# A change to a kernel

A Trainium2 kernel in raw Bass. Each change is traced through the code before it is run; then its result is given, and at the end why.

## The inputs

From the reference program:

~~~python
kernel_name = 'mk_conv_attn_hybrid_d2_conv_nchw512_r4_4478a4'
~~~

The reference program's inputs, by name, type and shape:

~~~text
x: float32 [2, 128, 16, 16]
L0_conv_log_A: float32 [16]
L0_conv_dt_w: float32 [16]
L0_conv_dt_b: float32 []
L0_conv_ln_w: float32 [16, 16]
L0_conv_ln_b: float32 [16, 16]
L1_attn_w_qkv: float32 [384, 128]
L1_attn_w_out: float32 [128, 128]
L1_attn_b_out: float32 [128]
~~~

## The kernel

This version passes the check below. Parts that the changes do not touch are left out, as marked.

~~~python
import math
from contextlib import ExitStack
import concourse.bass as bass
from concourse import mybir
F32 = mybir.dt.float32
F16 = mybir.dt.float16
BF16 = mybir.dt.bfloat16
U32 = mybir.dt.uint32
I32 = mybir.dt.int32
ALU = mybir.AluOpType
ACT = mybir.ActivationFunctionType
AX_X = mybir.AxisListType.X
P = 128
B, C, HW = 2, 128, 256
D = 16
HALVES = HW // P
NT = B * HALVES
ROWS = P // D
GROUP = C // 32
HEADS, HD = 8, 16
HG = 4
NG = B * HEADS // HG
VW = 32
EPS = 1e-5
DECAY = -math.log(0.9)
# ... lines 26 to 33 stand in the diff
            return ctx.enter_context(nc.sbuf_tensor(name, shape, dt))
        def sem(name):
            return ctx.enter_context(nc.semaphore(name))
        x_sb = sb("x_sb", [P, B, HW])
        wqkv_sb = sb("wqkv_sb", [P, 3, P])
        wout_sb = sb("wout_sb", [P, P])
        wout_pad = sb("wout_pad", [P, 2, HG, VW])
        params = sb("params", [5, P])
# ... lines 42 to 48 stand in the diff
        exp_loga = sb("exp_loga", [P, D])
        ident = sb("ident", [P, P])
        ident16 = sb("ident16", [P, P], F16)
# ... lines 52 to 57 stand in the diff
        cmv = sb("cmv", [P, B, 3])
        gmv = sb("gmv", [P, B, 3])
        negvar = sb("negvar", [P, B])
        rs_in = sb("rs_in", [P, 2, B])
        rs_ln = sb("rs_ln", [P, 2, B])
# ... lines 63 to 65 left out
        xh = sb("xh", [P, B, HW])
        y0 = sb("y0", [P, B, HW])
        xn = sb("xn", [P, NT, C])
# ... lines 69 to 75 left out
        hs = sb("hs", [P, NT, C])
        t1 = sb("t1", [P, NT, C])
        t1b = sb("t1b", [P, NT, C])
        tst = sb("tst", [P, NT, 6])
        tmv = sb("tmv", [P, NT, 2])
        tln = sb("tln", [P, NT])
# ... lines 82 to 94 stand in the diff
        on = sb("on", [P, NG, HW // VW, VW])
        oT = sb("oT", [P, NG, HW])
        t2 = sb("t2", [P, NT, C])
        fst = sb("fst", [P, NT, 6])
        fmv = sb("fmv", [P, NT, 2])
        fln = sb("fln", [P, NT])
        frs = sb("frs", [P, NT])
        xf = sb("xf", [P, NT, C])
        t3 = sb("t3", [P, NT, C])
        mark = sb("mark", [P, NT])
        is_shl = sb("is_shl", [P, NT])
        sgn = sb("sgn", [P, NT])
        either = sb("either", [P, NT])
        twos = sb("twos", [P, NT])
        cand = sb("cand", [P, NT, 3, D])
        first = sb("first", [P, NT, 3], I32)
        idx = sb("idx", [P, NT, 3], U32)
        val = sb("val", [P, NT], U32)
        amt = sb("amt", [P, NT], U32)
        shifted = sb("shifted", [P, NT], U32)
        nib = sb("nib", [P, NT, 2], U32)
        eq = sb("eq", [P, NT, 2, D])
        warm = sb("warm", [P, 512], BF16)
        y_sb = sb("y_sb", [P, B, HW])
        ps = ctx.enter_context(nc.psum_tensor("ps", [P, 8, 512], F32))
        xhT_ps, aT_ps, y0T_ps = ps[:, 0:2, 0:HW], ps[:, 2:6:2, 0:HW], ps[:, 3:6:2, 0:HW]
        w_ps = ps[:, 6, :]
# ... lines 122 to 140 stand in the diff
        s_gst, s_gps, s_rsin, s_rs = sem("gstats"), sem("gavg_done"), sem("rs_in"), sem("rs_ready")
        s_y0c, s_xh, s_y0 = sem("y0_coefs"), sem("xh_ready"), sem("y0_ready")
        s_xhT, s_y0T, s_pcolT, s_wTp = sem("xhT_done"), sem("y0T_done"), sem("pcolT_done"), sem("wT_done")
        s_pcol, s_dtw, s_wT, s_ela = sem("pcol_ready"), sem("dtw_ready"), sem("wT_ready"), sem("expA_ready")
        s_xnv, s_xna, s_z = sem("xn_dve"), sem("xn_act"), sem("z_done")
        s_warm = sem("warm_ready")
        s_scan, s_tst = sem("scan_done"), sem("tstats_ready")
# ... lines 148 to 158 stand in the diff
        s_proj, s_t2 = sem("proj_done"), sem("t2_ready")
        s_xf, s_t2xf, s_add = sem("xf_ready"), sem("t2_plus_xf"), sem("first_window_added")
        s_t1b, s_fmv, s_frs = sem("t1b_ready"), sem("fvar_ready"), sem("frs_ready")
# ... lines 162 to 174 stand in the diff
            sp.dma_start(x_sb[:], xv).then_inc(s_x, 16)
            sp.dma_start(wqkv_sb[:], w_qkv.rearrange("(k p) h -> p k h", p=P)).then_inc(s_wqkv, 16)
            sp.dma_start(wout_sb[:], w_out).then_inc(s_wout, 16)
            yv = out.rearrange("b c h w -> c b (h w)")
            for b in range(B):
# ... lines 180 to 183 left out
        def _(pool):
            given = {}
            def link(*many, s=s_pool):
                for ins in many:
                    given[s] = given.get(s, 0) + 1
                    ins.then_inc(s, 1)
                pool.wait_ge(s, given[s])
            link(pool.memset(ident[:], 0.0))
            link(pool.memset(group_avg[:], 1.0 / GROUP))
            link(pool.memset(row_mask[:], 1.0))
            link(pool.affine_select(out=ident[:], in_=ident[:], compare_op=ALU.not_equal, fill=1.0, base=0,
                               pattern=[[-1, P]], channel_multiplier=1), s=s_ident)
            gv = group_avg[:].rearrange("p (g i) -> p g i", i=GROUP)
            link(pool.affine_select(out=gv, in_=gv, compare_op=ALU.is_ge, fill=0.0, base=0,
                                    pattern=[[-GROUP, P // GROUP], [0, GROUP]], channel_multiplier=1))
            link(pool.affine_select(out=gv, in_=gv, compare_op=ALU.is_ge, fill=0.0, base=GROUP - 1,
                               pattern=[[GROUP, P // GROUP], [0, GROUP]], channel_multiplier=-1), s=s_gavg)
            link(pool.affine_select(out=row_mask[:], in_=row_mask[:], compare_op=ALU.is_ge, fill=0.0, base=0,
                                    pattern=[[-D, ROWS]], channel_multiplier=1))
            link(pool.affine_select(out=row_mask[:], in_=row_mask[:], compare_op=ALU.is_ge, fill=0.0, base=D - 1,
# ... lines 204 to 227 stand in the diff
                      allow_small_or_imprecise_dtypes=True), s=s_consts)
            pool.wait_ge(s_bc, 48)
            for b in range(B):
                pool.wait_ge(s_t1, b + 1)
                for t in tiles(b):
                    pool.tensor_tensor(t1b[:, t, :], t1[:, t, :], bout_bc[:], ALU.add).then_inc(s_t1b, 1)
            for g in range(NG - 1):
                pool.wait_ge(s_rsum, g + 1)
                pool.tensor_tensor(on[:, g, :, :], pvq[:, g, :, :],
                                   rsum[:, g, :].unsqueeze(2).broadcast_to([P, HW // VW, VW]), ALU.mult)\
                    .then_inc(s_on, 1)
            for t in range(NT):
                pool.wait_ge(s_xf, t + 1)
                pool.tensor_tensor(t3[:, t, :], t2[:, t, :], xf[:, t, :], ALU.add).then_inc(s_t2xf, 1)
        @block.scalar
        def _(act):
# ... lines 244 to 249 left out
            act.dma_start(params[4:5, :].rearrange("p (r d) -> p r d", d=D),
                          dt_w.rearrange("(a r d) -> a r d", a=1, r=1).broadcast_to([1, ROWS, D]))\
               .then_inc(s_params, 16)
            act.dma_start(loga_bc[:], log_A.rearrange("(a d) -> a d", a=1).broadcast_to([P, D])).then_inc(s_bc, 16)
            act.dma_start(dtb_bc[:], dt_b.broadcast_to([P, 1])).then_inc(s_bc, 16)
            act.dma_start(bout_bc[:], b_out.rearrange("(a d) -> a d", a=1).broadcast_to([P, P])).then_inc(s_bc, 16)
            steps = [0]
            def link(ins):
                steps[0] += 1
                ins.then_inc(s_act, 1)
                act.wait_ge(s_act, steps[0])
# ... lines 261 to 264 left out
            def y0_part(b):
                act.activation(y0[:, b, :], x_sb[:, b, :], ACT.Identity, bias=neg_ms[:, b:b + 1],
# ... lines 267 to 270 left out
            for h in range(HALVES):
                act.activation(xn[:, HALVES + h, :], xhT_ps[:, 1, P * h:P * (h + 1)], ACT.Identity,
                               bias=pcol[:, 2 + h:3 + h], scale=pcol[:, h:h + 1]).then_inc(s_xna, 1)
            act.wait_ge(s_bc, 48)
            act.activation(exp_loga[:], loga_bc[:], ACT.Exp).then_inc(s_ela, 1)
            for b in range(B):
                act.wait_ge(s_z, b + 1)
                act.activation(sp_abs[:, b, :], z_ps[b], ACT.Abs, bias=dtb_bc[:]).then_inc(s_abs, 1)
                act.wait_ge(s_abs, b + 1)
                link(act.activation(sp_exp[:, b, :], sp_abs[:, b, :], ACT.Exp, scale=-1.0))
                act.activation(sp_ln[:, b, :], sp_exp[:, b, :], ACT.Ln, bias=1.0).then_inc(s_spl, 1)
                if b == 0:
                    y0_part(1)
                act.wait_ge(s_spa, b + 1)
# ... lines 285 to 295 stand in the diff
                act.activation(trs[:, 2 * b:2 * b + 2], tln[:, 2 * b:2 * b + 2], ACT.Exp, scale=-0.5)\
# ... lines 297 to 320 stand in the diff
                act.activation(frs[:, 2 * b:2 * b + 2], fln[:, 2 * b:2 * b + 2], ACT.Exp, scale=-0.5)\
                   .then_inc(s_frs, 1)
            def exponentials(c):
                act.wait_ge(s_s2, c + 1)
# ... lines 325 to 350 stand in the diff
                exponentials(2 * g + 1)
            token_scale(1)
            act.wait_ge(s_yT, HALVES)
            act.copy(y_sb[:, 0, :].rearrange("p (t c) -> p t c", c=P), y_ps[0]).then_inc(s_y[0], 1)
            act.wait_ge(s_yT, HALVES + 1)
            act.copy(y_sb[:, 1, 0:P], y_ps[1][:, 0, :]).then_inc(s_y[1], 1)
        @block.vector
        def _(dve):
            steps = [0]
            def link(*many):
                for ins in many:
                    steps[0] += 1
# ... lines 363 to 368 stand in the diff
            for b in range(B):
                dve.scalar_tensor_tensor(cmv[:, b, 2:3], cmv[:, b, 0:1], cmv[:, b, 0:1], cmv[:, b, 1:2],
                                         ALU.mult, ALU.add).then_inc(s_gst, 1)
            dve.wait_ge(s_gps, 1)
            link(dve.tensor_copy(gmv[:], g_ps))
            link(*[dve.scalar_tensor_tensor(negvar[:, b:b + 1], gmv[:, b, 0:1], gmv[:, b, 0:1], gmv[:, b, 2:3],
                                            ALU.mult, ALU.subtract) for b in range(B)])
            link(dve.tensor_scalar(rs_in[:, 0, :], negvar[:], -1.0, EPS, ALU.mult, ALU.add))
            dve.scalar_tensor_tensor(rs_in[:, 1, :], rs_in[:, 0, :], EPS, cmv[:, :, 1], ALU.mult, ALU.add)\
# ... lines 378 to 382 left out
            dve.tensor_scalar(dtw_blocks[:], row_mask[:], pcol[:, 4:5], None, ALU.mult).then_inc(s_dtw, 1)
            dve.wait_ge(s_rs, 1)
            for b in range(B):
                dve.tensor_scalar(xh[:, b, :], x_sb[:, b, :], cmv[:, b, 0:1], rs[:, 1, b:b + 1],
                                  ALU.subtract, ALU.mult).then_inc(s_xh, 1)
                if b == 0:
                    dve.tensor_scalar(one_s[:], rs[:, 0, :], 1.0, None, ALU.add).then_inc(s_y0c, 1)
                    dve.scalar_tensor_tensor(neg_ms[:], gmv[:, :, 0], -1.0, rs[:, 0, :], ALU.mult, ALU.mult)\
                       .then_inc(s_y0c, 1)
            dve.wait_ge(s_xhT, 1)
            for h in range(HALVES):
                dve.tensor_scalar(xn[:, h, :], xhT_ps[:, 0, P * h:P * (h + 1)], pcol[:, h:h + 1], pcol[:, 2 + h:3 + h],
                                  ALU.mult, ALU.add).then_inc(s_xnv, 1)
            dve.wait_ge(s_bc, 48)
            for b in range(B):
                dve.wait_ge(s_abs, b + 1)
                link(dve.tensor_scalar(sp_relu[:, b, :], z_ps[b], dtb_bc[:], 0.0, ALU.add, ALU.max))
                dve.wait_ge(s_spl, b + 1)
                link(dve.tensor_tensor(sp_sum[:, b, :], sp_relu[:, b, :], sp_ln[:, b, :], ALU.add))
                dve.wait_ge(s_ela, 1)
                dve.tensor_tensor(sp_a[:, b, :], sp_sum[:, b, :], exp_loga[:], ALU.mult).then_inc(s_spa, 1)
            def scan(b):
                dve.wait_ge(s_aT, b + 1)
                dve.wait_ge(s_xna if b else s_xnv, 2)
                for t in tiles(b):
                    dve.tensor_tensor_scan(hs[:, t, :], aT_ps[:, b, P * (t % 2):P * (t % 2 + 1)], xn[:, t, :], 0.0,
                                           ALU.mult, ALU.add).then_inc(s_scan, 1)
            def add_y0(b):
                dve.wait_ge(s_y0T, b + 1)
                dve.wait_ge(s_scan, 2 * b + 2)
                dve.tensor_tensor(t1[:, 2 * b:2 * b + 2, :], y0T_ps[:, b, :].rearrange("p (t c) -> p t c", c=C),
                                  hs[:, 2 * b:2 * b + 2, :], ALU.add).then_inc(s_t1, 1)
                dve.wait_ge(s_t1, b + 1)
                for t in tiles(b):
                    dve.bn_stats(tst[:, t, :], t1[:, t, :]).then_inc(s_tst, 1)
            def aggregate(b):
                for t in tiles(b):
                    dve.wait_ge(s_tst, t + 1)
                    dve.bn_aggr(tmv[:, t, :], tst[:, t, :]).then_inc(s_tmv, 1)
            def norm_tokens(b):
                dve.wait_ge(s_trs, b + 1)
                dve.wait_ge(s_tmv, 2 * b + 2)
                for t in tiles(b):
                    dve.tensor_scalar(xt[:, t, :], t1[:, t, :], tmv[:, t, 0:1], trs[:, t:t + 1],
                                      ALU.subtract, ALU.mult).then_inc(s_xt, 1)
            scan(0)
            add_y0(0)
            aggregate(0)
            scan(1)
            norm_tokens(0)
# ... lines 433 to 455 stand in the diff
            def normalise(g):
                dve.wait_ge(s_rsum, g + 1)
                dve.tensor_tensor(on[:, g, :, :], pvq[:, g, :, :],
                                  rsum[:, g, :].unsqueeze(2).broadcast_to([P, HW // VW, VW]), ALU.mult)\
                   .then_inc(s_on, 1)
# ... lines 461 to 463 left out
            def residual(b):
                dve.wait_ge(s_proj, b + 1)
                dve.wait_ge(s_t1b, 2 * b + 2)
                dve.tensor_tensor(t2[:, 2 * b:2 * b + 2, :], proj_ps[b],
                                  t1b[:, 2 * b:2 * b + 2, :], ALU.add).then_inc(s_t2, 1)
            def token_stats(b):
                dve.wait_ge(s_t2, b + 1)
                link(*[dve.bn_stats(fst[:, t, :], t2[:, t, :]) for t in tiles(b)])
                for t in tiles(b):
                    dve.bn_aggr(fmv[:, t, :], fst[:, t, :]).then_inc(s_fmv, 1)
            def token_norm(b):
                dve.wait_ge(s_frs, b + 1)
                dve.wait_ge(s_fmv, 2 * b + 2)
                for t in tiles(b):
                    dve.tensor_scalar(xf[:, t, :], t2[:, t, :], fmv[:, t, 0:1], frs[:, t:t + 1],
                                      ALU.subtract, ALU.mult).then_inc(s_xf, 1)
            def find_channels(b):
                ts = slice(HALVES * b, HALVES * (b + 1))
                dve.wait_ge(s_xf, HALVES * (b + 1))
                link(*[dve.scalar_tensor_tensor(cand[:, ts, k, :], xf[:, ts, LO + WIN * k:LO + WIN * k + D], 0.5,
                                                index_less_16[:].unsqueeze(1).broadcast_to([P, HALVES, D]),
                                                ALU.is_gt, ALU.mult) for k in range(3)],
                     dve.tensor_scalar(is_shl[:, ts], xf[:, ts, SHL], 0.5, None, ALU.is_gt),
                     dve.tensor_scalar(mark[:, ts], xf[:, ts, 0], 0.5, 2.0, ALU.is_gt, ALU.mult))
                link(dve.tensor_reduce(first[:, ts, :], cand[:, ts, :, :], AX_X, ALU.min),
                     dve.scalar_tensor_tensor(either[:, ts], xf[:, ts, SHR], 0.5, is_shl[:, ts], ALU.is_gt, ALU.max),
                     dve.tensor_scalar(sgn[:, ts], is_shl[:, ts], 2.0, -1.0, ALU.mult, ALU.add))
                link(dve.tensor_scalar(idx[:, ts, :], first[:, ts, :].bitcast(U32), 15, None, ALU.bitwise_and),
                     dve.tensor_tensor(twos[:, ts], either[:, ts], mark[:, ts], ALU.mult))
            def look_up(b):
                ts = slice(HALVES * b, HALVES * (b + 1))
                link(*[dve.tensor_scalar(amt[:, t:t + 1], idx[:, t, 2:3], sgn[:, t:t + 1], 16.0, ALU.mult, ALU.add)
                       for t in tiles(b)],
                     dve.scalar_tensor_tensor(val[:, ts], idx[:, ts, 1], 16.0, idx[:, ts, 0], ALU.mult, ALU.add))
# ... lines 498 to 500 left out
                link(dve.tensor_tensor(eq[:, ts, :, :],
                                       iota_i[:].unsqueeze(1).unsqueeze(1).broadcast_to([P, HALVES, 2, D]),
                                       nib[:, ts, :].unsqueeze(3).broadcast_to([P, HALVES, 2, D]), ALU.is_equal))
            def add_outputs(b):
                dve.wait_ge(s_t2xf, HALVES * (b + 1))
                for k in range(2):
                    for t in tiles(b):
                        if k == 1:
                            dve.wait_ge(s_add, t + 1)
                        window = t3[:, t, OUT_LO + WIN * k:OUT_LO + WIN * k + D]
# ... lines 511 to 548 stand in the diff
            invert(0)
# ... lines 550 to 556 stand in the diff
            largest(14)
# ... lines 558 to 564 stand in the diff
            find_channels(0)
            by_query(2)
            invert(2)
            look_up(0)
            by_dim(2)
# ... lines 570 to 580 left out
            dve.wait_ge(s_yT, NT)
            dve.tensor_copy(y_sb[:, 1, P:HW], y_ps[1][:, 1, :]).then_inc(s_y[1], 1)
        @block.tensor
        def _(pe):
# ... lines 585 to 587 left out
            pe.wait_ge(s_ident, 1)
            pe.wait_ge(s_params, 48)
            pe.transpose(pcol_ps, params[:], ident[0:5, 0:5]).then_inc(s_pcolT, 1)
            pe.wait_ge(s_wqkv, 16)
            for k in range(3):
                last = pe.transpose(w_ps[:, P * k:P * (k + 1)], wqkv_sb[:, k, :], ident[:])
            last.then_inc(s_wTp, 1)
            def keep_warm(n, bank=0):
                for _ in range(n):
                    pe.matmul(ps[:, bank, :], warm[:, 0:P], warm[:], start=True, stop=True)
            for b in range(B):
                pe.wait_ge(s_xh, b + 1)
                for h in range(HALVES):
                    last = pe.transpose(xhT_ps[:, b, P * h:P * (h + 1)], xh[:, b, P * h:P * (h + 1)],
                                        ident[:])
                last.then_inc(s_xhT, 1)
            pe.wait_ge(s_dtw, 1)
            for b, s_xn in enumerate((s_xnv, s_xna)):
                for h in range(HALVES):
                    pe.wait_ge(s_xn, h + 1 if b == 0 else HALVES)
                    last = pe.matmul(z_ps[b][:, ROWS * h:ROWS * (h + 1)], xn[:, 2 * b + h, :], dtw_blocks[:],
                                     start=True, stop=True)
                last.then_inc(s_z, 1)
            for b in range(B):
                pe.wait_ge(s_y0, b + 1)
                for h in range(HALVES):
                    last = pe.transpose(y0T_ps[:, b, P * h:P * (h + 1)], y0[:, b, P * h:P * (h + 1)],
                                        ident[:])
                last.then_inc(s_y0T, 1)
            def decays_by_token(b):
                pe.wait_ge(s_dec, b + 1)
                for h in range(HALVES):
                    last = pe.transpose(aT_ps[:, b, P * h:P * (h + 1)],
                                        decay[:, b, ROWS * h:ROWS * (h + 1), :].rearrange("p r c -> p (r c)"), ident[:])
                last.then_inc(s_aT, 1)
            decays_by_token(0)
# ... lines 624 to 723 stand in the diff
                    last.then_inc(s_pv, 1)
            def project(b):
                if b == 0:
                    pe.wait_ge(s_max, B * HEADS - 1)
                    steps = [(t, g) for t in range(HALVES) for g in range(2)]
                else:
                    pe.wait_ge(s_max, B * HEADS)
                    pe.wait_ge(s_t2, 1)
                    steps = [(t, g) for g in range(2) for t in range(HALVES)]
                for t, g in steps:
                    pe.wait_ge(s_oT, 2 * b + g + 1)
                    last = pe.matmul(proj_ps[b][:, t, :], oT[:, 2 * b + g, P * t:P * (t + 1)], woutT[:, g, :],
                                     start=(g == 0), stop=(g == 1))
                last.then_inc(s_proj, 1)
            def output(b):
                pe.wait_ge(s_t3[b], HALVES)
                if b == 0:
                    pe.wait_ge(s_exp, B * HEADS // 2)
                else:
# ... lines 743 to 787 stand in the diff
            project(1)
            output(0)
            keep_warm(WARM_OUT, 2)
            output(1)
# ... lines 792 to 794 left out
def kernel(**inputs):
# ... lines 796 to 807 left out
    for i, (shape, dtype) in enumerate(_OUTS):
# ... lines 809 to 813 left out
~~~

## The check

Each version is built for the chip and then run in the instruction-level simulator with its race detector on. The run must end, and the outputs must be finite and agree with the reference within bounds. A version can fail by a data race, a semaphore race, a deadlock, NaN or inf, wrong values, a read of memory that it has not written, or a refusal by the build. The simulator fills memory that was never written with NaN and refuses most reads of bytes that still belong to an earlier tile.

## Change 1, to the kernel above

~~~diff
--- before.py
+++ after.py
@@ -26,8 +26,9 @@
 LO, OUT_LO, SHL, SHR = 16, 32, 39, 40
 WIN = 4
 LN_EXP_SET = 6
-WARM_Z, WARM_SCAN, WARM_MAX, WARM_PV, WARM_OUT = 1, 5, 2, 8, 7
-SHIFT_UNIT = 256.0
+WARM_Z, WARM_SCAN, WARM_PV, WARM_OUT = 1, 5, 8, 7
+SPARE = HD
+LAG = HG + 2
 def conv_attn_ffn(nc, x, log_A, dt_w, dt_b, ln_w, ln_b, w_qkv, w_out, b_out, out):
     with ExitStack() as ctx:
         def sb(name, shape, dt=F32):
@@ -42,7 +43,8 @@
         loga_bc = sb("loga_bc", [P, D])
         dtb_bc = sb("dtb_bc", [P, 1])
         bout_bc = sb("bout_bc", [P, P])
-        wT = sb("wT", [P, 3, P])
+        wT = sb("wT", [P, 2, HEADS, VW])
+        wvT = sb("wvT", [P, P])
         woutT = sb("woutT", [P, 2, P])
         pcol = sb("pcol", [P, 5])
         dtw_blocks = sb("dtw_blocks", [P, ROWS])
@@ -52,6 +54,7 @@
         group_avg = sb("group_avg", [P, P])
         row_mask = sb("row_mask", [P, ROWS])
         qmk = sb("qmk", [P, HW], F16)
+        spare_one = sb("spare_one", [P, 1])
         index_less_16 = sb("index_less_16", [P, D])
         iota_i = sb("iota_i", [P, D])
         cst = sb("cst", [P, B, 6])
@@ -82,13 +85,11 @@
         trs = sb("trs", [P, NT])
         xt = sb("xt", [P, NT, C])
         xtT = sb("xtT", [P, NT * P])
-        q_parts = sb("q_parts", [P, NT, HEADS, 2, 2, HD], F16)
-        k_parts = sb("k_parts", [P, NT, HEADS, 2, 2, HD], F16)
-        stacks = sb("stacks", [P, 2, HEADS, NT * P], F16)
-        qT, kT = stacks[:, 0, :, :], stacks[:, 1, :, :]
+        qS = sb("qS", [P, NG, HW])
+        kS = sb("kS", [P, NG, HW])
+        q2S = sb("q2S", [P, NG, HW])
         v_aug = sb("v_aug", [P, NT, HEADS, VW])
-        negmax = sb("negmax", [P, NG, HALVES, HG])
-        mparts = sb("mparts", [P, NG, HALVES, HG, VW], F16)
+        negmax = sb("negmax", [P, NG, HALVES, HG, VW])
         probs = sb("probs", [P, B * HEADS, HALVES, HW])
         pvq = sb("pvq", [P, NG, HW // VW, VW])
         rsum = sb("rsum", [P, NG, HW // VW])
@@ -122,19 +123,21 @@
         g_ps = ps[:, 7, 0:6].rearrange("p (b k) -> p b k", k=3)
         pcol_ps = ps[:, 5, 0:5]
         z_ps = [ps[:, 7, HW:HW + D], ps[:, 1, HW:HW + D]]
-        xtT_ps = ps[:, 0:2, 0:HW]
-        qkv_ps = ps[:, 2:6, :]
-        stacks_ps = [ps[:, bank, :].bitcast(F16).rearrange("p (o a t) -> p o a t", o=2, a=2) for bank in (6, 7, 6, 6)]
+        xtT_ps = [ps[:, 0, 0:HW], ps[:, 5, 0:HW]]
+        q_ps = [ps[:, bank, 0:HW] for bank in (6, 2, 6, 7)]
+        k_ps = [ps[:, 7, 0:HW], ps[:, 3, 0:HW], ps[:, 6, HW:2 * HW], ps[:, 7, HW:2 * HW]]
+        v_ps = [ps[:, 4, P * t:P * (t + 1)] for t in range(NT)]
         s1_ps = [ps[:, 0, :], ps[:, 1, :]]
         s2_ps = [ps[:, 2:4, :], ps[:, 4:6, :]]
-        woutT_ps = ps[:, 7, 0:2 * P]
-        mT_ps = ps[:, 7, 0:HW // 2].bitcast(F16)
-        pv_ps = [ps[:, bank, 0:HW] for bank in (6, 6, 6, 7)]
+        q2_ps = ps[:, 7, 0:HW]
+        woutT_ps = ps[:, 1, 0:2 * P]
+        pv_ps = ps[:, 6, 0:HW]
         proj_ps = [ps[:, 0, 0:HW].rearrange("p (t c) -> p t c", c=C), ps[:, 0:2, HW:HW + C]]
         y_ps = [ps[:, 4, 0:HW].rearrange("p (t c) -> p t c", c=C), ps[:, 4:6, HW:HW + C]]
         s_x = sem("x_in")
         s_wqkv, s_wout, s_params, s_bc = sem("wqkv_in"), sem("wout_in"), sem("params_in"), sem("bc_in")
         s_ident, s_gavg, s_consts, s_pad = sem("ident"), sem("gavg"), sem("consts"), sem("pads")
+        s_spare = sem("spare_row")
         s_pool = sem("pool_step")
         s_dve = sem("dve_step")
         s_act = sem("act_step")
@@ -148,11 +151,10 @@
         s_abs = sem("abs_ready")
         s_spl, s_spa, s_dec, s_aT = sem("softplus_ln"), sem("softplus_a"), sem("decay_ready"), sem("aT_done")
         s_t1, s_tmv, s_trs, s_xt = sem("t1_ready"), sem("tvar_ready"), sem("trs_ready"), sem("xt_ready")
-        s_xtTp, s_xtT, s_qkv = sem("xtT_done"), sem("xtT_ready"), sem("qkv_done")
-        s_hi, s_v, s_lo = sem("hi_ready"), sem("v_ready"), sem("lo_ready")
-        s_stacks, s_even, s_odd = sem("stacks_done"), sem("even_stacks"), sem("odd_stacks")
-        s_s1, s_max, s_mp, s_mT = sem("s1_done"), sem("max_ready"), sem("mparts_ready"), sem("mT_done")
-        s_mre, s_mro = sem("even_shifts"), sem("odd_shifts")
+        s_xtTp, s_xtT = sem("xtT_done"), sem("xtT_ready")
+        s_q, s_k, s_vp = sem("q_done"), sem("k_done"), sem("v_done")
+        s_qS, s_kSd, s_kSa, s_v = sem("q_ready"), sem("k_ready_dve"), sem("k_ready_act"), sem("v_ready")
+        s_s1, s_max, s_q2, s_q2S = sem("s1_done"), sem("max_ready"), sem("shifted_q_done"), sem("shifted_q_ready")
         s_s2, s_exp, s_pv, s_oT = sem("s2_done"), sem("exp_done"), sem("pv_done"), sem("oT_ready")
         s_pvq, s_rsum, s_on = sem("pvq_ready"), sem("rsum_ready"), sem("on_ready")
         s_wpad, s_wo, s_woT = sem("wout_padded"), sem("woutT_done"), sem("woutT_ready")
@@ -162,13 +164,8 @@
         s_t3 = [sem(f"t3_ready{b}") for b in range(B)]
         s_yT, s_y, s_out = sem("yT_done"), [sem(f"out{b}_ready") for b in range(B)], sem("out_done")
         block = ctx.enter_context(nc.Block())
-        def twice(v):
-            return v.rearrange("p (h d) -> p h d", d=HD).unsqueeze(2).broadcast_to([P, HEADS, 2, HD])
         def tiles(b):
             return range(HALVES * b, HALVES * (b + 1))
-        def group_stacks(g, e):
-            b, pair = g // 2, 2 * (g % 2)
-            return stacks[:].rearrange("p o (a e) t -> p o a e t", e=2)[:, :, pair:pair + 2, e, HW * b:HW * (b + 1)]
         @block.sync
         def _(sp):
             xv = x.rearrange("b c h w -> c b (h w)")
@@ -204,24 +201,18 @@
                                pattern=[[D, ROWS]], channel_multiplier=-1), s=s_gavg)
             pool.wait_ge(s_ident, 1)
             link(pool.tensor_copy(ident16[:], ident[:]), s=s_consts)
-            qv, kv = (m.rearrange("p (g a e) t -> p g a e t", a=2, e=2) for m in (qT, kT))
-            for e in range(2):
-                free = slice(P // 2 * (1 - e), P // 2 * (2 - e))
-                link(pool.memset(kT.rearrange("p (a e) t -> p a e t", e=2)[free, :, e, :], 0.0))
-                for a in range(2):
-                    row = P // 2 * (1 - e) + VW * a
-                    link(pool.memset(kv[row:row + 2, :, a, e, :], SHIFT_UNIT), s=s_pad)
-                link(pool.memset(qT.rearrange("p (a e) t -> p a e t", e=2)[free, :, e, :], 0.0), s=s_pad)
-            link(pool.memset(v_aug[:], 0.0))
-            link(pool.memset(v_aug[:, :, :, HD:HD + 1], 1.0), s=s_pad)
-            link(pool.memset(mparts[:], 0.0), s=s_pad)
-            link(pool.iota(qmk[:], pattern=[[1, HW]], base=0, channel_multiplier=-1,
-                           allow_small_or_imprecise_dtypes=True))
-            link(pool.tensor_scalar(qmk[:], qmk[:], 0.0, 0.0, ALU.max, ALU.add), s=s_consts)
+            link(pool.memset(wT[:], 0.0), s=s_pad)
             link(pool.memset(wout_pad[:], 0.0))
             pool.wait_ge(s_wout, 16)
             pool.tensor_copy(wout_pad[:].rearrange("p g j w -> p (g j) w")[:, :, 0:HD],
                              wout_sb[:].rearrange("p (h d) -> p h d", d=HD)).then_inc(s_wpad, 1)
+            link(pool.memset(v_aug[:], 0.0))
+            pool.wait_ge(s_xh, B)
+            link(pool.memset(v_aug[:, :, :, HD:HD + 1], 1.0), s=s_pad)
+            link(pool.memset(negmax[:], 0.0), s=s_pad)
+            link(pool.iota(qmk[:], pattern=[[1, HW]], base=0, channel_multiplier=-1,
+                           allow_small_or_imprecise_dtypes=True))
+            link(pool.tensor_scalar(qmk[:], qmk[:], 0.0, 0.0, ALU.max, ALU.add), s=s_consts)
             link(pool.iota(iota_i[:], pattern=[[1, D]], base=0, channel_multiplier=0,
                       allow_small_or_imprecise_dtypes=True), s=s_consts)
             link(pool.iota(index_less_16[:], pattern=[[1, D]], base=-D, channel_multiplier=0,
@@ -285,11 +276,16 @@
                 act.activation(decay[:, b, :, :], sp_a[:, b, :].unsqueeze(2).broadcast_to([P, D, D]),
                                ACT.Exp, scale=-1.0).then_inc(s_dec, 1)
             act.wait_ge(s_wTp, 1)
-            act.mul(wT[:, 0, :], w_ps[:, 0:P], 1.0 / (math.sqrt(HD) * DECAY)).then_inc(s_wT, 1)
-            act.copy(wT[:, 1:3, :], w_ps[:, P:3 * P].rearrange("p (k h) -> p k h", k=2)).then_inc(s_wT, 1)
+            act.wait_ge(s_pad, 1)
+            act.mul(wT[:, 0, :, 0:HD], w_ps[:, 0:P].rearrange("p (h d) -> p h d", d=HD),
+                    1.0 / (math.sqrt(HD) * DECAY)).then_inc(s_wT, 1)
+            act.copy(wT[:, 1, :, 0:HD], w_ps[:, P:2 * P].rearrange("p (h d) -> p h d", d=HD)).then_inc(s_wT, 1)
+            act.copy(wvT[:], w_ps[:, 2 * P:3 * P]).then_inc(s_wT, 1)
+            act.wait_ge(s_wo, 1)
+            act.copy(woutT[:].rearrange("p g c -> p (g c)"), woutT_ps).then_inc(s_woT, 1)
             def by_channel(b):
                 act.wait_ge(s_xtTp, b + 1)
-                act.copy(xtT[:, HW * b:HW * (b + 1)], xtT_ps[:, b, :]).then_inc(s_xtT, 1)
+                act.copy(xtT[:, HW * b:HW * (b + 1)], xtT_ps[b]).then_inc(s_xtT, 1)
             for b in range(B):
                 act.wait_ge(s_tmv, 2 * b + 2)
                 link(act.activation(tln[:, 2 * b:2 * b + 2], tmv[:, 2 * b:2 * b + 2, 1], ACT.Ln, bias=EPS))
@@ -297,24 +293,22 @@
                    .then_inc(s_trs, 1)
                 if b == 0:
                     by_channel(0)
-            def high_parts(t):
-                act.wait_ge(s_qkv, t + 1)
-                act.copy(q_parts[:, t, :, 0, :, :], twice(qkv_ps[:, t, 0:P])).then_inc(s_hi, 1)
-                act.copy(k_parts[:, t, :, :, 0, :], twice(qkv_ps[:, t, P:2 * P])).then_inc(s_hi, 1)
-            def v_part(t):
-                act.wait_ge(s_lo, 2 * t + 2)
-                if t == 0:
-                    act.wait_ge(s_pad, 7)
-                act.copy(v_aug[:, t, :, 0:HD],
-                         qkv_ps[:, t, 2 * P:3 * P].rearrange("p (h d) -> p h d", d=HD)).then_inc(s_v, 1)
-            def even_stacks(g):
-                act.wait_ge(s_stacks, g + 1)
-                act.copy(group_stacks(g, 0)[0:P // 2], stacks_ps[g][0:P // 2]).then_inc(s_even, 1)
-            def even_shifts(g):
-                act.wait_ge(s_mT, g + 1)
-                act.copy(qT.rearrange("p (a e) t -> p a e t", e=2)[P // 2:P, 2 * (g % 2):2 * (g % 2) + 2, 0,
-                                                                      HW * (g // 2):HW * (g // 2 + 1)],
-                         mT_ps[P // 2:P, :].unsqueeze(1).broadcast_to([P // 2, 2, HW])).then_inc(s_mre, 1)
+            def queries(i):
+                act.wait_ge(s_q, i + 1)
+                act.copy(qS[:, i, :], q_ps[i]).then_inc(s_qS, 1)
+            def keys(i):
+                act.wait_ge(s_k, i + 1)
+                act.wait_ge(s_spare, 1)
+                act.activation(kS[:, i, :], k_ps[i], ACT.Identity, bias=spare_one[:]).then_inc(s_kSa, 1)
+            def v_part(b):
+                act.wait_ge(s_vp, HALVES * (b + 1))
+                if b == 0:
+                    act.wait_ge(s_pad, 2)
+                for t in tiles(b):
+                    act.copy(v_aug[:, t, :, 0:HD], v_ps[t].rearrange("p (h d) -> p h d", d=HD)).then_inc(s_v, 1)
+            def shifted_queries(i):
+                act.wait_ge(s_q2, i + 1)
+                act.copy(q2S[:, i, :], q2_ps).then_inc(s_q2S, 1)
             def token_scale(b):
                 act.wait_ge(s_fmv, 2 * b + 2)
                 link(act.activation(fln[:, 2 * b:2 * b + 2], fmv[:, 2 * b:2 * b + 2, 1], ACT.Ln, bias=EPS))
@@ -325,26 +319,17 @@
                 act.activation(probs[:, 2 * c:2 * c + 2, :, :].rearrange("p h k q -> p (h k q)"),
                                s2_ps[c % 2].rearrange("p a n -> p (a n)"), ACT.Exp, scale=DECAY)\
                    .then_inc(s_exp, 1)
-            high_parts(0)
-            high_parts(1)
+            queries(0)
+            queries(1)
             by_channel(1)
-            even_stacks(0)
-            even_stacks(1)
-            high_parts(2)
             v_part(0)
+            queries(2)
+            keys(2)
+            queries(3)
+            keys(3)
             v_part(1)
-            high_parts(3)
-            act.wait_ge(s_wo, 1)
-            act.copy(woutT[:].rearrange("p g c -> p (g c)"), woutT_ps).then_inc(s_woT, 1)
-            v_part(2)
-            v_part(3)
-            even_shifts(0)
-            even_stacks(2)
-            exponentials(0)
-            even_stacks(3)
-            exponentials(1)
-            for g in range(1, NG):
-                even_shifts(g)
+            for g in range(NG):
+                shifted_queries(g)
                 if g == NG - 1:
                     token_scale(0)
                 exponentials(2 * g)
@@ -363,6 +348,9 @@
                     ins.then_inc(s_dve, 1)
                 dve.wait_ge(s_dve, steps[0])
             dve.memset(warm[:], 0.0).then_inc(s_warm, 1)
+            dve.wait_ge(s_ident, 1)
+            dve.tensor_reduce(spare_one[:], ident[:].rearrange("p (j w) -> p j w", w=VW)[:, :, SPARE], AX_X, ALU.add)\
+               .then_inc(s_spare, 1)
             dve.wait_ge(s_x, 16)
             link(*[dve.bn_stats(cst[:, b, :], x_sb[:, b, :]) for b in range(B)])
             link(*[dve.bn_aggr(cmv[:, b, 0:2], cst[:, b, :]) for b in range(B)])
@@ -433,23 +421,14 @@
             add_y0(1)
             aggregate(1)
             norm_tokens(1)
-            def low_parts(t):
-                dve.wait_ge(s_hi, 2 * t + 2)
-                dve.tensor_tensor(q_parts[:, t, :, 1, :, :], twice(qkv_ps[:, t, 0:P]), q_parts[:, t, :, 0, :, :],
-                                  ALU.subtract).then_inc(s_lo, 1)
-                dve.tensor_tensor(k_parts[:, t, :, :, 1, :], twice(qkv_ps[:, t, P:2 * P]), k_parts[:, t, :, :, 0, :],
-                                  ALU.subtract).then_inc(s_lo, 1)
-            def odd_stacks(g):
-                dve.wait_ge(s_stacks, g + 1)
-                dve.tensor_copy(group_stacks(g, 1)[P // 2:P], stacks_ps[g][P // 2:P]).then_inc(s_odd, 1)
-            def odd_shifts(g):
-                dve.wait_ge(s_mT, g + 1)
-                dve.tensor_copy(qT.rearrange("p (a e) t -> p a e t", e=2)[0:P // 2, 2 * (g % 2):2 * (g % 2) + 2, 1,
-                                                                             HW * (g // 2):HW * (g // 2 + 1)],
-                                mT_ps[0:P // 2, :].unsqueeze(1).broadcast_to([P // 2, 2, HW])).then_inc(s_mro, 1)
+            def keys(i):
+                dve.wait_ge(s_k, i + 1)
+                if i == 0:
+                    dve.wait_ge(s_spare, 1)
+                dve.tensor_scalar(kS[:, i, :], k_ps[i], spare_one[:], None, ALU.add).then_inc(s_kSd, 1)
             def by_query(g):
                 dve.wait_ge(s_pv, g + 1)
-                dve.transpose(pvq[:, g, :, :].rearrange("p a w -> p (a w)"), pv_ps[g]).then_inc(s_pvq, 1)
+                dve.transpose(pvq[:, g, :, :].rearrange("p a w -> p (a w)"), pv_ps).then_inc(s_pvq, 1)
             def invert(g):
                 dve.wait_ge(s_pvq, g + 1)
                 dve.reciprocal(rsum[:, g, :], pvq[:, g, :, HD]).then_inc(s_rsum, 1)
@@ -511,38 +490,16 @@
                         dve.scalar_tensor_tensor(window, eq[:, t, k, :], twos[:, t:t + 1], window, ALU.mult, ALU.add)\
                            .then_inc((s_add, s_t3[b])[k], 1)
             def largest(h):
-                g = h // HG
-                quadrant = 2 * (1 - h % 2) + h % HG // 2
+                g, j = h // HG, h % HG
+                if h == 0:
+                    dve.wait_ge(s_pad, 3)
                 dve.wait_ge(s_s1, h + 1)
-                dve.tensor_reduce(negmax[:, g, :, quadrant], s1_ps[h % 2].rearrange("p (q k) -> p q k", q=HALVES),
+                dve.tensor_reduce(negmax[:, g, :, j, SPARE], s1_ps[h % 2].rearrange("p (q k) -> p q k", q=HALVES),
                                   AX_X, ALU.max, negate=True).then_inc(s_max, 1)
-                if h % HG == HG - 1:
-                    dve.wait_ge(s_max, h + 1)
-                    if g == 0:
-                        dve.wait_ge(s_pad, 8)
-                    parts = [mparts[:, g, :, :, i] for i in range(2)]
-                    link(dve.tensor_scalar(parts[0], negmax[:, g, :, :], 1 / SHIFT_UNIT, None, ALU.mult))
-                    dve.scalar_tensor_tensor(parts[1], negmax[:, g, :, :], 1 / SHIFT_UNIT, parts[0],
-                                             ALU.mult, ALU.subtract).then_inc(s_mp, 1)
-            low_parts(0)
-            low_parts(1)
-            odd_stacks(0)
-            largest(0)
-            largest(1)
-            odd_stacks(1)
-            largest(2)
-            low_parts(2)
-            largest(3)
-            low_parts(3)
-            largest(4)
-            odd_shifts(0)
-            largest(5)
-            odd_stacks(2)
-            largest(6)
-            largest(7)
-            odd_stacks(3)
-            largest(8)
-            odd_shifts(1)
+            keys(0)
+            keys(1)
+            for h in range(9):
+                largest(h)
             largest(9)
             by_query(0)
             largest(10)
@@ -550,7 +507,6 @@
             largest(11)
             largest(12)
             by_dim(0)
-            odd_shifts(2)
             largest(13)
             by_query(1)
             invert(1)
@@ -558,7 +514,6 @@
             by_dim(1)
             largest(15)
             residual(0)
-            odd_shifts(3)
             token_stats(0)
             dve.wait_ge(s_consts, 4)
             token_norm(0)
@@ -624,100 +579,98 @@
             pe.wait_ge(s_warm, 1)
             keep_warm(WARM_Z)
             decays_by_token(1)
+            pe.wait_ge(s_wpad, 1)
+            for g in range(2):
+                last = pe.transpose(woutT_ps[:, P * g:P * (g + 1)],
+                                    wout_pad[:, g, :, :].rearrange("p j w -> p (j w)"), ident[:])
+            last.then_inc(s_wo, 1)
             keep_warm(WARM_SCAN)
             def by_channel(b):
                 for t in tiles(b):
                     pe.wait_ge(s_xt, t + 1)
-                    last = pe.transpose(xtT_ps[:, b, P * (t % 2):P * (t % 2 + 1)], xt[:, t, :], ident[:])
+                    last = pe.transpose(xtT_ps[b][:, P * (t % 2):P * (t % 2 + 1)], xt[:, t, :], ident[:])
                 last.then_inc(s_xtTp, 1)
-            def qkv(t):
-                b = t // HALVES
-                pe.wait_ge(s_wT, 2)
-                pe.wait_ge(s_t1, b + 1)
-                pe.wait_ge(s_xtT, b + 1)
-                pe.matmul(qkv_ps[:, t, 0:3 * P], xtT[:, P * t:P * (t + 1)],
-                          wT[:, 0:3, :].rearrange("p k h -> p (k h)"), start=True, stop=True).then_inc(s_qkv, 1)
-            by_channel(0)
-            qkv(0)
-            qkv(1)
-            by_channel(1)
-            pe.wait_ge(s_consts, 1)
-            def transpose_stacks(g):
-                b = g // 2
-                pe.wait_ge(s_lo, 2 * HALVES * (b + 1))
-                if g >= 2:
-                    pe.wait_ge(s_even, (1, 3)[g - 2])
-                    pe.wait_ge(s_odd, (1, 3)[g - 2])
-                for o, parts in enumerate((q_parts, k_parts)):
-                    for a in range(2):
-                        for t in range(HALVES):
-                            h = HG * (g % 2) + 2 * a
-                            last = pe.transpose(stacks_ps[g][:, o, a, P * t:P * (t + 1)],
-                                                parts[:, 2 * b + t, h:h + 2, :, :, :]
-                                                .rearrange("p h i j d -> p (h i j d)"), ident16[:])
-                last.then_inc(s_stacks, 1)
-            def transpose_wout():
-                pe.wait_ge(s_wpad, 1)
-                pe.wait_ge(s_even, 2)
-                pe.wait_ge(s_odd, 2)
-                for g in range(2):
-                    last = pe.transpose(woutT_ps[:, P * g:P * (g + 1)],
-                                        wout_pad[:, g, :, :].rearrange("p j w -> p (j w)"), ident[:])
-                last.then_inc(s_wo, 1)
-            def scores_by_query(h):
-                b, e = h // HEADS, h % HEADS
-                pe.wait_ge(s_even, h // HG + 1)
-                pe.wait_ge(s_odd, h // HG + 1)
-                if h == 0:
-                    pe.wait_ge(s_pad, 6)
-                if h >= 2:
-                    pe.wait_ge(s_max, h - 1)
+            def heads_qk(i):
+                b, g = i // 2, i % 2
+                if i == 2:
+                    pe.wait_ge(s_qS, 1)
+                elif i == 3:
+                    pe.wait_ge(s_kSd, 1)
+                for k, dst, done in ((0, q_ps[i], s_q), (1, k_ps[i], s_k)):
+                    pe.matmul(dst, wT[:, k, HG * g:HG * (g + 1), :].rearrange("p j w -> p (j w)"),
+                              xtT[:, HW * b:HW * (b + 1)], start=True, stop=True).then_inc(done, 1)
+            def values_in(b):
+                if b == 0:
+                    pe.wait_ge(s_scan, NT)
+                else:
+                    pe.wait_ge(s_v, HALVES)
+                for t in tiles(b):
+                    pe.matmul(v_ps[t], xtT[:, P * t:P * (t + 1)], wvT[:], start=True, stop=True).then_inc(s_vp, 1)
+            def rows(m, i, j, lo, hi):
+                return m[VW * j:VW * (j + 1), i, lo:hi]
+            def scores_by_query(h, t):
+                i, j = h // HG, h % HG
+                if t == 0:
+                    pe.wait_ge(s_qS, i + 1)
+                    if i < 2:
+                        pe.wait_ge(s_kSd, i + 1)
+                    else:
+                        pe.wait_ge(s_kSa, i - 1)
+                    if h == 1:
+                        pe.wait_ge(s_woT, 1)
+                    if h >= 2:
+                        pe.wait_ge(s_max, h - 1)
+                last = pe.matmul(s1_ps[h % 2][:, HW * t:HW * (t + 1)], rows(qS, i, j, P * t, P * (t + 1)),
+                                 rows(kS, i, j, 0, HW), start=True, stop=True)
+                if t == HALVES - 1:
+                    last.then_inc(s_s1, 1)
+            def shift_queries(i):
+                pe.wait_ge(s_max, HG * (i + 1))
+                if i == 0:
+                    pe.wait_ge(s_qS, NG)
+                    pe.wait_ge(s_kSa, 2)
+                else:
+                    pe.wait_ge(s_q2S, i)
+                pe.matmul(q2_ps, wT[:, 0, HG * (i % 2):HG * (i % 2 + 1), :].rearrange("p j w -> p (j w)"),
+                          xtT[:, HW * (i // 2):HW * (i // 2 + 1)], start=True, stop=False)
                 for t in range(HALVES):
-                    last = pe.matmul(s1_ps[h % 2][:, HW * t:HW * (t + 1)],
-                                     qT[:, e, HW * b + P * t:HW * b + P * (t + 1)],
-                                     kT[:, e, HW * b:HW * (b + 1)], start=True, stop=True)
-                last.then_inc(s_s1, 1)
-            def shift_rows(g):
-                pe.wait_ge(s_mp, g + 1)
-                if g == 0:
-                    pe.wait_ge(s_woT, 1)
+                    last = pe.matmul(q2_ps[:, P * t:P * (t + 1)], negmax[:, i, t, :, :].rearrange("p j w -> p (j w)"),
+                                     ident[:], start=False, stop=(t == HALVES - 1))
+                last.then_inc(s_q2, 1)
+            def distances(c):
+                if c >= 2:
+                    pe.wait_ge(s_exp, c - 1)
+                elif c == 0:
+                    pe.wait_ge(s_qS, 2)
+                    pe.wait_ge(s_kSd, 2)
+                    pe.wait_ge(s_consts, 2)
                 else:
-                    pe.wait_ge(s_mre, g)
-                    pe.wait_ge(s_mro, g)
-                for t in range(HALVES):
-                    last = pe.transpose(mT_ps[:, P * t:P * (t + 1)],
-                                        mparts[:, g, t, :, :].rearrange("p h w -> p (h w)"), ident16[:])
-                last.then_inc(s_mT, 1)
-            def scores_by_key(h):
-                c, b, e = h // 2, h // HEADS, h % HEADS
-                pe.wait_ge(s_mre if h % 2 == 0 else s_mro, h // HG + 1)
-                if h % 2 == 0:
-                    if c >= 2:
-                        pe.wait_ge(s_exp, c - 1)
-                    else:
-                        pe.wait_ge(s_lo, 2 * HALVES * (c + 1))
-                        pe.wait_ge(s_v, HALVES * (c + 1))
-                        pe.wait_ge(s_consts, 2)
-                for t in range(HALVES):
-                    dst = s2_ps[c % 2][:, h % 2, HW * t:HW * (t + 1)]
-                    pe.matmul(dst, kT[:, e, HW * b + P * t:HW * b + P * (t + 1)], qT[:, e, HW * b:HW * (b + 1)],
-                              start=True, stop=False)
-                    last = pe.matmul(dst[:, P * t:HW], ident16[:], qmk[:, 0:HW - P * t], start=False, stop=True)
-                if h % 2 == 1:
+                    pe.wait_ge(s_v, NT)
+                for e in range(2):
+                    pe.matmul(s2_ps[c % 2][:, e, 0:HW], ident16[:], qmk[:], start=True, stop=False,
+                              skip_group_check=True)
+                    pe.matmul(s2_ps[c % 2][:, e, HW + P:2 * HW], ident16[:], qmk[:, 0:P], start=False, stop=False,
+                              skip_group_check=True)
+            def scores_by_key(h, t):
+                i, j, c = h // HG, h % HG, h // 2
+                if t == 0:
+                    pe.wait_ge(s_q2S, i + 1)
+                last = pe.matmul(s2_ps[c % 2][:, h % 2, HW * t:HW * (t + 1)], rows(kS, i, j, P * t, P * (t + 1)),
+                                 rows(q2S, i, j, 0, HW), start=False, stop=(t == HALVES - 1), skip_group_check=True)
+                if h % 2 == 1 and t == HALVES - 1:
                     last.then_inc(s_s2, 1)
             def values(g, t):
                 b = g // 2
-                if g == NG - 1:
-                    pe.wait_ge(s_mre, NG)
-                    pe.wait_ge(s_mro, NG)
-                elif g > 0:
-                    pe.wait_ge(s_pvq, g)
-                else:
-                    pe.wait_ge(s_odd, NG)
-                    pe.wait_ge(s_even, NG)
-                pe.wait_ge(s_exp, 2 * g + 2)
+                if t == 0:
+                    if g > 0:
+                        pe.wait_ge(s_pvq, g)
+                    else:
+                        pe.wait_ge(s_qS, NG)
+                        pe.wait_ge(s_kSa, 2)
+                        pe.wait_ge(s_v, NT)
+                    pe.wait_ge(s_exp, 2 * g + 2)
                 for j in range(HG):
-                    last = pe.matmul(pv_ps[g][VW * j:VW * (j + 1), :],
+                    last = pe.matmul(pv_ps[VW * j:VW * (j + 1), :],
                                      v_aug[:, 2 * b + t, HG * (g % 2) + j, :], probs[:, HG * g + j, t, :],
                                      start=(t == 0), stop=(t == HALVES - 1))
                 if t == HALVES - 1:
@@ -743,45 +696,36 @@
                     pe.wait_ge(s_y[0], 1)
                 for t in range(HALVES):
                     pe.transpose(y_ps[b][:, t, :], t3[:, 2 * b + t, :], ident[:]).then_inc(s_yT, 1)
-            transpose_stacks(0)
-            transpose_stacks(1)
-            scores_by_query(0)
-            scores_by_query(1)
-            qkv(2)
-            qkv(3)
-            scores_by_query(2)
-            keep_warm(WARM_MAX, 6)
-            scores_by_query(3)
-            transpose_wout()
-            scores_by_query(4)
-            shift_rows(0)
-            scores_by_query(5)
-            transpose_stacks(2)
-            scores_by_key(0)
-            scores_by_key(1)
-            scores_by_query(6)
-            scores_by_key(2)
-            transpose_stacks(3)
-            scores_by_query(7)
-            scores_by_key(3)
-            for g in range(2, NG):
-                scores_by_query(HG * g)
-                shift_rows(g - 1)
-                scores_by_query(HG * g + 1)
-                values(g - 2, 0)
-                values(g - 2, 1)
-                scores_by_query(HG * g + 2)
-                scores_by_key(HG * g - 4)
-                scores_by_key(HG * g - 3)
-                scores_by_query(HG * g + 3)
-                scores_by_key(HG * g - 2)
-                scores_by_key(HG * g - 1)
-            project(0)
-            shift_rows(3)
-            for h in range(HG * (NG - 1), HG * NG):
-                scores_by_key(h)
-            values(2, 0)
-            values(2, 1)
+            by_channel(0)
+            pe.wait_ge(s_wT, 3)
+            pe.wait_ge(s_xtT, 1)
+            heads_qk(0)
+            heads_qk(1)
+            values_in(0)
+            by_channel(1)
+            for h in range(2):
+                for t in range(HALVES):
+                    scores_by_query(h, t)
+            pe.wait_ge(s_xtT, 2)
+            heads_qk(2)
+            heads_qk(3)
+            values_in(1)
+            for h in range(2, B * HEADS + LAG):
+                if h >= LAG and h % 2 == 0:
+                    if (h - LAG) % HG == 0:
+                        shift_queries((h - LAG) // HG)
+                    distances((h - LAG) // 2)
+                for t in range(HALVES):
+                    if h < B * HEADS:
+                        scores_by_query(h, t)
+                    if h >= LAG:
+                        scores_by_key(h - LAG, t)
+                if h % HG == HG - 1 and h >= LAG + HG + 1:
+                    g = (h - LAG - HG - 1) // HG
+                    values(g, 0)
+                    values(g, 1)
+                    if g == 1:
+                        project(0)
             values(3, 0)
             values(3, 1)
             keep_warm(WARM_PV, 2)
~~~

### Trace

1. The diff, in order:
- Constants: `WARM_MAX` and `SHIFT_UNIT` go, `SPARE = 16` and `LAG = 6` come.
- SBUF: `wT` becomes [P,2,8,32], and `wvT`, `spare_one`, `qS`, `kS`, `q2S` are new. `q_parts`, `k_parts`, `stacks` and `mparts` go, and `negmax` gains a VW axis.
- PSUM: `xtT_ps` in banks 0/5; `q_ps` in 6,2,6,7; `k_ps` in 7,3,6(upper),7(upper); `v_ps` in 4; `q2_ps` in 7; `woutT_ps` in 1; `pv_ps` in 6.
- Semaphores: `s_spare`, `s_q`, `s_k`, `s_vp`, `s_qS`, `s_kSd`, `s_kSa`, `s_q2`, `s_q2S` are added and the stack ones removed.
- Pool: three `s_pad` steps, and `wout_pad` is moved earlier.
- ACT: weight copies, `queries`, `keys`, `v_part`, `shifted_queries`.
- DVE: `spare_one`, `keys`, and `largest` writing column SPARE.
- PE: early wout transpose, `heads_qk`, `values_in`, `shift_queries`, `distances` and a lagged loop.

2. Space. The two F16 part arrays took 2·4·8·2·2·16·2 = 16384 bytes and `stacks` 16384. The additions are 3·4·256·4 = 12288 for `qS`/`kS`/`q2S`, about 4 KiB for `negmax`, and little else. Use shrinks, so there is no space fault.

3. Pool and constants. `link(pool.memset(wT[:], 0.0), s=s_pad)` gives 1, the `v_aug` ones 2, `negmax` 3. The waits are ACT `s_pad` 1 and 2 and DVE `s_pad` 3, each met by one engine that itself waits after each step. `s_consts` still counts ident16, qmk, iota_i, index_less_16, so 2 means qmk and 4 means all. `pool.wait_ge(s_xh, B)` follows the `s_gavg` increments and `s_wpad`, and `s_xh` comes from DVE work that needs only the earlier ones. It closes no cycle.

4. Is the spare row meaningful? `ident[:]...[:, :, SPARE]` reduced over four j gives 1 on partitions with p%32 = 16. `wT[..., 16:32]` stays zero, so q row 16 is 0 and k row 16 becomes 1. The first scores are unaffected. `shift_queries` adds negmax transposed by `ident`, which puts -max on row 16, and k's 1 there subtracts it. The columns beside SPARE are zero through `s_pad` 3. The values are right.

5. The early wout transpose goes to bank 1. z_ps[1] in that bank was read by the ACT Abs and the DVE relu. Both precede `s_dec` 2, which `decays_by_token(1)` awaits. ACT waits `s_wo` after both decays, so no cycle arises. `scores_by_query(1, 0)` waits `s_woT` 1 before it overwrites bank 1. This closes.

6. First pair. `heads_qk(0)` writes bank 6, freed by `s_wT` 3, then bank 7. `heads_qk(1)` writes 2 and 3, whose readers `scan(0)` and `add_y0(0)` lie behind `s_xtT` 1. ACT reads 6 while PE writes 7, 2 and 3; DVE reads 7 while PE writes 2 and 3. `values_in(0)` awaits `s_scan` 4 for bank 4. `by_channel(1)` writes bank 5 after `s_xt` 3, past `add_y0(1)`. All of these are separate banks.

7. Third pair, i = 2. `q_ps[2]` is `ps[:, 6, 0:HW]` and `k_ps[2]` is `ps[:, 6, HW:2 * HW]`, which is one bank and all partitions. The PE waits once, `pe.wait_ge(s_qS, 1)`. The q matmul then does `.then_inc(done, 1)`, raising `s_q` to 3, and the k matmul follows with no wait. ACT's `queries(2)` does `act.wait_ge(s_q, i + 1)`, i.e. `s_q` >= 3, then copies bank 6 columns 0:256. Does anything hold ACT back until the k matmul is finished? `s_k` 3 is awaited only in `keys(2)`, after `queries(2)`. Does anything hold PE back? The k matmul has no wait on `s_qS` 3. Nothing orders the bank 6 read with the bank 6 write.

8. Could an earlier ACT step order them by accident? Before `queries(2)` ACT runs `by_channel(1)` (`s_xtTp` 2) and `v_part(0)` (`s_vp` 2). Both were raised before `heads_qk(2)` was issued. PE first runs four score matmuls, so ACT may well be parked at `s_q` >= 3 and start exactly as the k matmul streams. The Trainium skill's page "PSUM — Partial Sum Buffer" says that two engines touching one bank and quadrant at the same time raise a collision even at disjoint columns, and that the hardware does not arbitrate. The different columns therefore do not help.

9. i = 3 repeats it. PE waits `s_kSd` 1, writes `q_ps[3]` in bank 7 columns 0:256, raises `s_q` to 4, then writes `k_ps[3]` in bank 7 columns 256:512. `queries(3)` reads bank 7 at `s_q` >= 4, unordered with that k write. By contrast `values_in` pairs two writes in bank 4 with `act.wait_ge(s_vp, HALVES * (b + 1))`, so ACT starts after both, and `values_in(1)` waits `s_v` 2. The bank discipline is absent only in these heads.

10. Accumulation bits. `distances` starts each bank on 0:256, clearing the whole bank. The second matmul fills 384:512 with clear bits. Key scores at t = 0 add on 0:256; at t = 1 they overwrite 256:384 and add on 384:512. This equals the old sum. `shift_queries` starts q2 and adds both halves on set bits. Its banks were released by `s_qS` 4, `s_kSa` 2, then `s_q2S`.

11. Deadlock over the lagged loop. h = 6: `s_max` 4. h = 10: `s_max` 8, `s_q2S` up to 2. h = 11: `values(0)` needs `s_exp` 2, from keys 0 to 3 done at h = 6..9. DVE's `by_query(0)` sits after `largest(9)`, and score 11 needs only `s_max` 10. h = 15: score 15 needs `s_max` 14, `largest(13)` precedes `by_query(1)`, then `values(1)` and `project(0)` with `s_max` 15. h = 18: `s_max` 16. h = 19: `values(2)`. No cycle is found.

12. Weighing. Arithmetic, memory initialisation and progress hold up. The faults are the two unordered same-bank pairs: bank 6 (`queries(2)` against the `k_ps[2]` matmul), met first, and bank 7 (`queries(3)` against `k_ps[3]`). The missing order holds on every schedule, and the timing makes an actual overlap likely. The forecast is a PSUM bank conflict, reported as a data race. The remaining doubt is whether the detector works by bank rather than by byte.

Verdict before the run: it fails with a data race (chance of passing: 12 in 100).

### Result

The version failed with a data race.

~~~text
PsumBankConflict: PSUM bank conflict (core 0): Activation READ(ps) and the earlier PE WRITE(ps) both use PSUM bank 6, partitions 0-31, and nothing orders them: the earlier instruction is PE instruction #45 and engine Activation is only synchronized with PE instructions through #44.
Prior Instruction I-563 :  PE Matmult out=[dt.float32@ps_set+3328:[[4096, 128], [1, 256]]] in=[dt.float32@xtT_set+256:[[512, 128], [1, 256]], dt.float32@wT_set+256:[[512, 128], [1, 128]]] start_tensor_calc=True stop_tensor_calc=True tile_size=(128, 128) tile_position=(0, 0)  update:S[k_done]++1
Current Instruction I-191 : ACT TensorCopy wait:S[q_done]>=3 out=[dt.float32@qS_set+512:[[1024, 128], [1, 256]]] in=[dt.float32@ps_set+3072:[[4096, 128], [1, 256]]]  update:S[q_ready]++1
~~~

## Trying a fix

Steps 7 and 9 found it: the message's PE instruction #45 is the `k_ps[2]` write in bank 6, and `s_q` >= 3 synchronizes ACT only through #44. ACT must await `s_k`; for i = 3, bank 7 needs the same. Waiting in `queries` mends both.

~~~diff
--- before.py
+++ after.py
@@ -296,4 +296,6 @@
             def queries(i):
                 act.wait_ge(s_q, i + 1)
+                if i >= 2:
+                    act.wait_ge(s_k, i + 1)
                 act.copy(qS[:, i, :], q_ps[i]).then_inc(s_qS, 1)
             def keys(i):
~~~

With `s_k` at 3 or 4, both writes into the shared bank have finished before ACT reads it. No cycle arises, because `heads_qk(2)` and `heads_qk(3)` await only `s_qS` 1 and `s_kSd` 1, both raised without `queries(2)`. No count or space changes. The first stop may have hidden a later bank conflict or a fault in the lagged loop, but a recount of banks and waits finds none, so passing is likely. Chance of passing: 83 in 100.

The patched version passed the check.

The pass confirms that the wait on `s_k` closes the bank 6 pair and that no deadlock or wrong value lay behind it; the patched version was not run on a chip. The wait cures the fault. It gives up the overlap of each `queries` copy, for i = 2 and 3, with its k matmul, which one shared bank cannot allow. The bank 7 half was not tested alone, though the code shows the same pair.

## Why change 1 failed

The rule that decides the case is that two engines on one PSUM bank and quadrant conflict even at disjoint columns; it comes from the Trainium skill's page "PSUM — Partial Sum Buffer", and the message applies it. Before the change, each tile's q, k and v came from one matmul into one bank, and one increment of `s_qkv` announced it. On a chip, overlapping accesses would raise an error status and could give the reading engine wrong data.

The trace in hindsight. The forecast before the run was right. Step 7 decided it, and the result settles step 12's doubt whether the detector goes by bank. Step 9's second pair is real by the code, and the patched version orders it with the same wait.

Step 2 miscounts: 2·4·8·2·2·16·2 is 8192, so the two F16 part arrays took 8192 bytes and not 16384. With the 16384 of `stacks` and the 2048 of `mparts` removed, against 12288 for `qS`/`kS`/`q2S`, about 4 KiB for `negmax` and about 1 KiB for `wT` and `wvT`, use still shrinks, so its conclusion stands.

Step 8's timing of ACT parked at the wait is a guess, not run. Step 11's freedom from deadlock is supported by the pass.

To carry over. When a change packs two matmul outputs into one PSUM bank with separate semaphores, check that another engine's read of the first output also waits for the matmul that writes the second, or that this matmul waits for the read.
